# A change to a kernel

A Trainium2 kernel in raw Bass. Each change is traced through the code before it is run; then its result is given, and at the end why.

## The inputs

From the reference program:

~~~python
kernel_name = 'mk_adj_resnorm_d1_adj_r2_fb550d'
_drawn_inputs = setup_inputs
def setup_inputs(seed: int=0):
    np.random.seed(seed)
    _w = jnp.asarray
    def _rec_inputs():
        import jax
        import jax.numpy as jnp
        _gk = jax.random.key(seed)
        x = 7.22e-05 + 1 * jax.random.normal(jax.random.fold_in(_gk, 1), (2048, 512), jnp.float32)
        _w = (1.0 + jnp.arange(2048, dtype=jnp.float32)) ** (-0.5)
        _w = _w / _w.mean()
        _pij = jnp.clip(0.000976562 * _w[:, None] * _w[None, :], 0.0, 1.0)
        _a = jax.random.uniform(jax.random.fold_in(_gk, 2), (2048, 2048)) < _pij
        _a = jnp.logical_or(_a, jnp.swapaxes(_a, -1, -2))
        _a = jnp.logical_or(_a, jnp.eye(2048, dtype=bool))
        _af = _a.astype(jnp.float32)
        _d = jnp.maximum(_af.sum(-1), 1.0) ** (-0.5)
        _af = _af * _d[..., :, None] * _d[..., None, :]
        adj = _af
        return (x, adj)
    x, adj = _rec_inputs()
    def _L0_gnn_setup():
        import jax, jax.numpy as jnp
        import numpy as np
        N = 4096
        D = 512
        def adjacent_mat(adj):
            adj = adj + jnp.eye(adj.shape[0], dtype=adj.dtype)
            deg = jnp.sum(adj, axis=1)
            dinv = jnp.where(deg > 0, deg ** (-0.5), 0.0).astype(adj.dtype)
            return dinv[:, None] * adj * dinv[None, :]
        key = jax.random.key(seed)
        k1, k2 = jax.random.split(key)
        x = jax.random.normal(k1, (N, D), dtype=jnp.float32)
        Coefficient2 = 1e-08 * jnp.ones((N, N), dtype=jnp.float32)
        A = jax.random.uniform(k2, (N, N), dtype=jnp.float32)
        return {'x': x, 'Coefficient2': Coefficient2, 'A': A}
    _L0_gnn_all = _L0_gnn_setup()
    _L0_gnn_in = {k: v for k, v in _L0_gnn_all.items() if k in ()}
    del _L0_gnn_all
    return {'x': x, 'adj': adj}
def setup_inputs(seed=0):
    import zlib
    import numpy as np
    out = dict(_drawn_inputs(seed))
    spreads = {}
    factors = {}
    for name, (base, spread) in spreads.items():
        noise = np.random.default_rng([zlib.crc32(name.encode()), seed]).standard_normal(out[name].shape)
        drawn = base * np.exp(spread * noise) if base else spread * noise
        out[name] = jnp.asarray(drawn.astype(out[name].dtype))
    for name, factor in factors.items():
        out[name] = (out[name] * factor).astype(out[name].dtype)
    return out
~~~

## The kernel

This version passes the check below.

~~~python
def build(nc, x, adj, out):
    from contextlib import ExitStack
    import concourse.bass as bass
    from concourse import mybir
    F32, F32R = mybir.dt.float32, mybir.dt.float32r
    ALU = mybir.AluOpType
    ACT = mybir.ActivationFunctionType
    AXIS = mybir.AxisListType
    P = 128
    N, D = x.shape
    NB = N // P
    G = 4
    NR = NB - G
    CB = 4
    NC = NB // CB
    S = 32
    NS = P // S
    SLOTS = 6
    KEPT = 4
    HALVED = 5
    F = 4
    PANEL = NB * P * F
    LOT = G * P * F
    EPS = 1e-5
    TINY = 1e-30
    REST = [3, 2, 1] + list(range(NR - 1, G - 1, -1))
    MADE = list(range(NR, NB)) + [0] + REST
    GROUPS = [3, 0, 2, 1]
    a_rows = adj.rearrange("(b p) (n c) -> b p n c", p=P, c=P)
    a_cols = adj.rearrange("(k p) (m c) -> m p k c", p=P, c=P)
    a_strips = adj.rearrange("(m q u) (g s c) -> m s q u g c", u=NS, q=S, s=NS, c=P)
    x_rows = x.rearrange("(b p) d -> b p d", p=P)
    out_rows = out.rearrange("(b p) d -> b p d", p=P)
    ctx = ExitStack()
    with ctx:
        place = [1152]
        def at(name, shape, dt, offset):
            return nc.alloc_sbuf_tensor_at(name, shape, dt, offset=offset)
        def room(size):
            offset = place[0]
            place[0] += -(-size // 32) * 32
            return offset
        def sb(name, shape, dt):
            size = F
            for n in shape[1:]:
                size *= n
            return at(name, shape, dt, room(size))
        def sem(name):
            return ctx.enter_context(nc.semaphore(name))
        u_hi = sb("u_hi", [P, NB, D], F32R)
        u_lo_at = room(NB * D * F)
        u_lo = at("u_lo", [P, NB, D], F32R, u_lo_at)
        u_x = at("u_x", [P, NB, D], F32, u_lo_at)
        store_at = room((NR - 1) * PANEL)
        store = at("store", [P, NB, NR - 1, P], F32, store_at)
        store_lo = at("store_lo", [P, NB, NR - 1, P], F32R, store_at)
        w_hi_at = room(2 * PANEL)
        w_hi = at("w_hi", [P, 2, NB, P], F32R, w_hi_at)
        early_at = place[0]
        col_slots = [sb(f"col_slot{j}", [P, NB - 2 - j, P], F32) for j in range(3)]
        c0_at = room(PANEL)
        c0 = at("c0", [P, NB, P], F32, c0_at)
        c0_lo = at("c0_lo", [P, NB, P], F32R, c0_at)
        col_acc = sb("col_acc", [P, NB - 1, P], F32)
        lots_at = room(KEPT * 2 * LOT)
        lots_s, lots_r = [[at(f"lots_{name}{j}", [P, n, 2, G, P], dt, where) for j, (n, where) in
                           enumerate(((KEPT, lots_at), (SLOTS - KEPT, w_hi_at + PANEL)))]
                          for name, dt in (("s", F32), ("r", F32R))]
        w_next = at("w_next", [P, NB, P], F32R, early_at)
        x_res = at("x_res", [P, 2, D], F32, early_at)
        y_out = at("y_out", [P, 2, D], F32, early_at + 2 * D * F)
        z3_at = early_at + PANEL
        z0_at = z3_at + 2 * CB * D * F
        z_raw_at = z0_at + 2 * CB * D * F
        z_raw = at("z_raw", [P, 2, 2, D], F32R, z_raw_at)
        assert z_raw_at + 2 * 2 * D * F <= place[0]
        def panel(p, of=store):
            return of[:, :, p - 1]
        z_early = {g: at(f"z{g}", [P, 2, CB, D], F32R, where) for g, where in ((3, z3_at), (0, z0_at))}
        z_panels = {2: 2, 1: 10}
        strips = [panel(p).rearrange("p (u g) c -> p u g c", u=NS) for p in (1, 9)]
        turned = [panel(p) for p in (8, 7)]
        w2_lo = [panel(p, store_lo) for p in (6, 5)]
        def z_tile(g, h, t):
            if g in z_early:
                return z_early[g][:, h, t]
            k, p = 4 * t + 2 * h, z_panels[g]
            return store_lo[:, k:k + 2, p - 1:p + 1].rearrange("p k m c -> p k (m c)")
        def z_strip(g, part, t):
            if g in z_early:
                return z_early[g][part:part + S, :, t]
            p = z_panels[g]
            return store_lo[part:part + S, 4 * t:4 * t + 4, p - 1:p + 1].rearrange("p k m c -> p k (m c)")
        ident = sb("ident", [P, P], F32)
        ident2 = sb("ident2", [P, P], F32)
        ones = sb("ones", [P, 1], F32)
        mhalf = sb("mhalf", [P, 1], F32)
        part_sum = sb("part_sum", [P, NB, 5], F32)
        row_sum = sb("row_sum", [P, NB], F32)
        deg = sb("deg", [P, NB], F32)
        deg_pos = sb("deg_pos", [P, NB], F32)
        deg_safe = sb("deg_safe", [P, NB], F32)
        deg_pow = sb("deg_pow", [P, NB], F32)
        dinv = sb("dinv", [P, NB], F32)
        dinv_half = sb("dinv_half", [P, NB], F32)
        stats = sb("stats", [P, 2, 6], F32)
        mean_var = sb("mean_var", [P, 2, 2], F32)
        var_eps = sb("var_eps", [P, 2], F32)
        rstd = sb("rstd", [P, 2], F32)
        ps = ctx.enter_context(nc.psum_tensor("ps", [P, 8, CB * P], F32))
        acc_last = [ps[:, m] for m in range(G)]
        acc_first = ps[:, G]
        idle = ps[:, G + 1, 0:P]
        csum = ps[:, G + 1]
        tp = [ps[:, n].rearrange("p (b c) -> p b c", c=P) for n in (G + 2, G + 3)]
        parked = [ps[:, m].rearrange("p (b c) -> p b c", c=P) for m in range(G)]
        acc_rest = [ps[:, G + 3], csum, ps[:, G + 2], ps[:, 0]]
        acc2 = [ps[:, 1], ps[:, 2]]
        s_const = sem("constants_made")
        s_ident = sem("ident_made")
        s_in = [sem(f"step_loaded{k}") for k in range(NB)]
        s_half = [sem(f"step_half_loaded{k}") for k in range(1, HALVED)]
        s_in0 = [sem(f"step0_half_loaded{h}") for h in range(2)]
        s_x = [sem(f"x_loaded{k}") for k in range(NB)]
        s_tc = sem("cols_transposed")
        s_add = sem("row_chunk_added")
        s_c0 = sem("col0_chunk_added")
        s_d0 = sem("col0_diag_added")
        s_diag = sem("store_diag_added")
        s_diagl = sem("lot_diag_added")
        s_tm = sem("row_mirrored_in_psum")
        s_mir = sem("mirror_stored")
        s_mhi = sem("corner_hi_ready")
        s_mlo = sem("corner_lo_ready")
        s_near = sem("next_col_acc_made")
        s_ca = sem("last_col_acc_made")
        s_cb = sem("col_acc_made")
        s_ones = sem("col_sum_in_psum")
        s_rsum = sem("row_summed")
        s_deg = sem("deg_made")
        s_safe = sem("deg_safe_made")
        s_pos = sem("deg_pos_made")
        s_pow = sem("deg_pow_made")
        s_dinv = sem("dinv_made")
        s_dhalf = sem("dinv_half_made")
        s_uh = sem("u_hi_ready")
        s_ul = sem("u_lo_ready")
        s_whi = sem("lot_hi_ready")
        s_wlo = sem("lot_lo_ready")
        s_p0hi = sem("panel0_hi_ready")
        s_p0lo = sem("panel0_lo_ready")
        s_prod = sem("step_multiplied")
        s_hi = sem("rest_hi_ready")
        s_lo = sem("rest_lo_ready")
        s_mm = sem("rest_panel_done")
        s_zh = sem("z_hi_ready")
        s_zl = sem("z_lo_ready")
        s_zstrip = [sem(f"z_in_strips{j}") for j in range(2)]
        s_row2 = [sem(f"strips_loaded{j}") for j in range(2)]
        s_at = sem("strips_turned")
        s_hi2 = sem("hi2_ready")
        s_lo2 = sem("lo2_ready")
        s_mm2 = sem("panel2_done")
        s_xres = [sem(f"xres_loaded{j}") for j in range(2)]
        s_res = sem("residual_added")
        s_stat = sem("stats_made")
        s_var = sem("var_made")
        s_veps = sem("var_eps_made")
        s_rstd = sem("rstd_made")
        s_y = sem("y_normalised")
        s_out = [sem(f"out_stored{j}") for j in range(2)]
        block = ctx.enter_context(nc.Block())
        def slot_of(k):
            return KEPT + k if k < SLOTS - KEPT else k % KEPT
        def lot(k, lots, part):
            j = slot_of(k)
            return lots[0][:, j, part] if j < KEPT else lots[1][:, j - KEPT, part]
        def lot_sum(k):
            return lot(k, lots_s, 0)
        def lot_lo(k):
            return lot(k, lots_r, 0)
        def lot_hi(k):
            return lot(k, lots_r, 1)
        def row(k, b0, b1):
            if b1 == 1:
                return c0[:, 0:1]
            if b0 >= NR:
                return lot_sum(k)[:, b0 - NR:b1 - NR]
            return store[:, k, b0 - 1:b1 - 1]
        def col(k, b0, b1):
            return c0[:, b0:b1] if k == 0 else col_slots[(k - 1) % 3][:, b0 - k - 1:b1 - k - 1]
        def chunks_of(k):
            if k == 0:
                return [(0, 1), (1, 5), (5, 9), (9, NR), (NR, NB)]
            return [(b, min(b + CB, NR)) for b in range(k, NR, CB)] + [(max(k, NR), NB)]
        def chunk_at(k):
            return sum(len(chunks_of(j)) for j in range(k))
        def mirrors_of(k):
            parts = [(i, max(b0, k + 1), b1) for i, (b0, b1) in enumerate(chunks_of(k)) if b1 > k + 1]
            return parts[-1:] + parts[:-1]
        def mirror_at(k):
            return sum(len(mirrors_of(j)) for j in range(1, min(k, NR)))
        MIRRORS = mirror_at(NR)
        FIRST = chunks_of(0)[1:]
        FIRST = [(0, FIRST[0][1])] + FIRST[1:]
        def first_group(k):
            return next(n for n, (b0, b1) in enumerate(FIRST) if b0 <= k < b1)
        def near_chunk(k):
            return chunk_at(k) + next(i for i, (b0, b1) in enumerate(chunks_of(k)) if b0 <= k + 1 < b1) + 1
        def last_part(k):
            return (max(k + 2, NR), NB) if k + 2 < NB else None
        def main_part(k):
            return (k + 2, NR) if k + 2 < NR else None
        def last_parts(k):
            return sum(last_part(j) is not None for j in range(k))
        def main_parts(k):
            return sum(main_part(j) is not None for j in range(k))
        def done_by(k):
            if k < 2 or k >= NR:
                return (G + 1) * max(k, 0)
            return (G + 1) * k - (1 if k == 2 else 2 if k == 3 else 3 if k < 8 else G + 1)
        def bank_of(k, i):
            return i % 2 if k < 2 else 0
        def hi_of(n):
            return w_next if n == 1 else w_hi[:, (n + 1) % 2 if n == 0 else n % 2]
        def w_hi2(j):
            return w_hi[:, 1 - j]
        def place_of(m):
            return S * (m % CB), m // CB
        def z_before(n):
            return 64 * (n // 2)
        @block.sync
        def _(sp):
            def load_first():
                h = 9
                sp.dma_start(c0[:, 1:h], a_cols[0, :, 1:h]).then_inc(s_in0[0], 16)
                sp.dma_start(c0[:, 0:1], a_rows[0, :, 0:1]).then_inc(s_in0[0], 16)
                sp.dma_start(store[:, 0, 0:h - 1], a_rows[0, :, 1:h]).then_inc(s_in0[0], 16)
                sp.dma_start(c0[:, h:NB], a_cols[0, :, h:NB]).then_inc(s_in0[1], 16)
                sp.dma_start(store[:, 0, h - 1:NR - 1], a_rows[0, :, h:NR]).then_inc(s_in0[1], 16)
                sp.dma_start(lot_sum(0), a_rows[0, :, NR:NB]).then_inc(s_in0[1], 16)
                sp.dma_start(u_x[:, 0], x_rows[0]).then_inc(s_x[0], 16)
            def load_step(k):
                early = s_half[k - 1] if k < HALVED else s_in[k]
                if k < NR:
                    sp.dma_start(store[:, k, k - 1:NR - 1], a_rows[k, :, k:NR]).then_inc(early, 16)
                if k < NB - 1:
                    if k > 3:
                        sp.wait_ge(s_tc, chunk_at(k - 2))
                    b = k + 2 * CB if k < HALVED else NB
                    sp.dma_start(col(k, k + 1, b), a_cols[k, :, k + 1:b]).then_inc(early, 16)
                    if b < NB:
                        sp.dma_start(col(k, b, NB), a_cols[k, :, b:NB]).then_inc(s_in[k], 16)
                if k >= SLOTS:
                    sp.wait_ge(s_prod, k - KEPT + 1)
                b = max(k, NR)
                sp.dma_start(lot_sum(k)[:, b - NR:G], a_rows[k, :, b:NB]).then_inc(s_in[k], 16)
                sp.dma_start(u_x[:, k], x_rows[k]).then_inc(s_x[k], 16)
            def z_to_strips(n):
                part, g = place_of(MADE[n])
                sp.wait_ge(s_zl, n + 1)
                for t in (0, 2, 1, 3):
                    sp.dma_start(z_strip(g, part, t).bitcast(F32),
                                 z_raw[S * t:S * t + S, n % 2].bitcast(F32)).then_inc(s_zstrip[n % 2], 16)
            def load_strips(q, j):
                for s in (0, 2, 1, 3):
                    sp.dma_start(strips[j][S * s:S * s + S], a_strips[q, s]).then_inc(s_row2[j], 16)
            load_first()
            for k in range(1, NB):
                load_step(k)
            for n in range(NB):
                z_to_strips(n)
                if n == 7:
                    sp.wait_ge(s_mm, 3)
                    load_strips(0, 0)
                if n == 10:
                    sp.wait_ge(s_mm, 6)
                    load_strips(1, 1)
                if n == 12:
                    for j in range(2):
                        sp.dma_start(x_res[:, j], x_rows[j]).then_inc(s_xres[j], 16)
            def next_panel(q, j):
                sp.wait_ge(s_at, NC * (q + 1))
                load_strips(q + 2, j)
                sp.wait_ge(s_res, q + 1)
                sp.dma_start(x_res[:, j], x_rows[q + 2]).then_inc(s_xres[j], 16)
                store_out(q, j)
            def store_out(q, j):
                sp.wait_ge(s_y, q + 1)
                sp.dma_start(out_rows[q], y_out[:, j]).then_inc(s_out[j], 16)
            with sp.Fori(0, NB // 2 - 1) as i:
                for j in range(2):
                    next_panel(2 * i + j, j)
            for j in range(2):
                store_out(NB - 2 + j, j)
            for j in range(2):
                sp.wait_ge(s_out[j], 16 * (NB // 2))
        @block.gpsimd
        def _(pool):
            nc.gpsimd.memset(ones[:], 1.0).then_inc(s_const, 1)
            nc.gpsimd.memset(ident[:], 0.0).then_inc(s_const, 1)
            nc.gpsimd.memset(ident2[:], 0.0).then_inc(s_const, 1)
            nc.gpsimd.memset(mhalf[:], -0.5).then_inc(s_const, 1)
            nc.gpsimd.memset(col_acc[:], 0.0).then_inc(s_const, 1)
            pool.wait_ge(s_const, 5)
            for t, v in ((ident, 1.0), (ident2, 2.0)):
                nc.gpsimd.affine_select(out=t[:], in_=t[:], compare_op=ALU.not_equal, fill=v, base=0,
                                        pattern=[[-1, P]], channel_multiplier=1).then_inc(s_ident, 1)
            pool.wait_ge(s_ident, 2)
            def accumulate(k, b0, b1, signal):
                nc.gpsimd.tensor_tensor(col_acc[:, b0 - 1:b1 - 1], col_acc[:, b0 - 1:b1 - 1], row(k, b0, b1),
                                        ALU.add).then_inc(signal, 1)
            def invert_root(k):
                pool.wait_ge(s_safe, k + 1)
                nc.gpsimd.tensor_tensor(deg_pow[:, k:k + 1], deg_safe[:, k:k + 1], mhalf[:],
                                        ALU.pow).then_inc(s_pow, 1)
                pool.wait_ge(s_pow, k + 1)
                pool.wait_ge(s_pos, k + 1)
                nc.gpsimd.tensor_tensor(dinv[:, k:k + 1], deg_pow[:, k:k + 1], deg_pos[:, k:k + 1],
                                        ALU.mult).then_inc(s_dinv, 1)
            for k in range(NB):
                if k == 0:
                    pool.wait_ge(s_add, near_chunk(0))
                    accumulate(0, 1, 2, s_near)
                invert_root(k)
                if main_part(k):
                    pool.wait_ge(s_ul, k + 1)
                    pool.wait_ge(s_wlo, k + 1)
                    accumulate(k, *main_part(k), s_cb)
                if k + 1 < NB - 1:
                    pool.wait_ge(s_add, near_chunk(k + 1))
                    pool.wait_ge(s_ca, last_parts(k + 1))
                    pool.wait_ge(s_cb, main_parts(k + 1))
                    accumulate(k + 1, k + 2, k + 3, s_near)
                if 1 <= k < NR:
                    diag = store[:, k, k - 1]
                    nc.gpsimd.tensor_tensor(diag, diag, ident2[:], ALU.add).then_inc(s_diag, 1)
            def rstd_of(q, j):
                pool.wait_ge(s_veps, q + 1)
                nc.gpsimd.tensor_tensor(rstd[:, j:j + 1], var_eps[:, j:j + 1], mhalf[:], ALU.pow).then_inc(s_rstd, 1)
            with pool.Fori(0, NB // 2) as i:
                for j in range(2):
                    rstd_of(2 * i + j, j)
        @block.tensor
        def _(pe):
            def passes(out_, hi, lo, mov_hi, mov_lo, first, last):
                nc.tensor.matmul(out_, hi, mov_hi, start=first, stop=False)
                nc.tensor.matmul(out_, hi, mov_lo, start=False, stop=False)
                return nc.tensor.matmul(out_, lo, mov_hi, start=False, stop=last)
            def first_step():
                for i, (b0, b1) in enumerate(chunks_of(0)):
                    if i in (0, 3):
                        pe.wait_ge(s_in0[i // 3], 48)
                    if i >= 2:
                        pe.wait_ge(s_add, i - 1)
                    for b in range(b0, b1):
                        if i:
                            nc.tensor.transpose(parked[i - 1][:, b - b0], row(0, b, b + 1)[:, 0], ident[:])
                    for b in range(b0, b1):
                        last = nc.tensor.transpose(tp[i % 2][:, b - b0], c0[:, b], ident[:])
                    last.then_inc(s_tc, 1)
            def transpose_cols(k, i, b0, b1):
                pe.wait_ge(s_add, chunk_at(k) + i - (k == 1 and i > 0))
                if k > NR + 1:
                    pe.wait_ge(s_mlo, k - 1 - NR)
                for b in range(b0, b1):
                    src = row(k, b, b + 1) if b == k else col(k, b, b + 1)
                    last = nc.tensor.transpose(tp[bank_of(k, i)][:, b - b0], src[:, 0], ident[:])
                last.then_inc(s_tc, 1)
            def mirror(k, n, i, b0, b1):
                pe.wait_ge(s_add, chunk_at(k) + i + 1)
                if n:
                    pe.wait_ge(s_mir, n)
                for b in range(b0, b1):
                    last = nc.tensor.transpose(tp[1][:, b - b0], row(k, b, b + 1)[:, 0], ident[:])
                last.then_inc(s_tm, 1)
            def mirror_corner(k):
                pe.wait_ge(s_diagl, k - NR + 1)
                pe.wait_ge(s_add, chunk_at(k + 2))
                for b in range(k + 1, NB):
                    last = nc.tensor.transpose(tp[0][:, b - k - 1], row(k, b, b + 1)[:, 0], ident[:])
                last.then_inc(s_tm, 1)
            def col_sums(k):
                pe.wait_ge(s_near, k)
                pe.wait_ge(s_deg, k)
                nc.tensor.matmul(csum[:, k:k + 1], col_acc[:, k - 1], ones[:], start=True, stop=True).then_inc(s_ones, 1)
            def multiply_unit(k, m):
                if m == 0:
                    pe.wait_ge(s_ul, k + 1)
                    pe.wait_ge(s_wlo, k + 1)
                    if k > NR:
                        pe.wait_ge(s_mlo, k - NR)
                if m < G:
                    if k == 0:
                        pe.wait_ge(s_c0, m + 1)
                    last = passes(acc_last[m], lot_hi(k)[:, m], lot_lo(k)[:, m], u_hi[:, k], u_lo[:, k],
                                  k == 0, k == NB - 1)
                else:
                    pe.wait_ge(s_p0lo, first_group(k) + 1)
                    last = passes(acc_first, w_hi[:, 0, k], c0_lo[:, k], u_hi[:, k], u_lo[:, k],
                                  k == 0, k == NB - 1)
                    last.then_inc(s_prod, 1)
            def multiply_rest(n, tiles):
                p = REST[n]
                for t in tiles:
                    if n == 0 and t == 0:
                        pe.wait_ge(s_mir, MIRRORS)
                    if t % CB == 0:
                        pe.wait_ge(s_lo, NC * n + t // CB + 1)
                    last = passes(acc_rest[n % 4], hi_of(n)[:, t], store_lo[:, t, p - 1], u_hi[:, t], u_lo[:, t],
                                  t == 0, t == NB - 1)
                if t == NB - 1:
                    last.then_inc(s_mm, 1)
            def keep_busy(n):
                for _ in range(n):
                    nc.tensor.transpose(idle, ident[:], ident[:])
            pe.wait_ge(s_ident, 2)
            keep_busy(20)
            first_step()
            keep_busy(36)
            units = [(j, m) for j in range(NB) for m in range(G + 1)]
            for k in range(1, NB):
                cols_left = list(enumerate(chunks_of(k)))
                mirrors_left = [(mirror_at(k - 1) + n, m) for n, m in enumerate(mirrors_of(k - 1))] if 2 <= k <= NR else []
                units_left = units[done_by(k - 1):done_by(k)]
                if k < HALVED:
                    pe.wait_ge(s_half[k - 1], 32)
                else:
                    pe.wait_ge(s_in[k], 16 * ((k < NR) + (k < NB - 1) + 1))
                if k > NR:
                    t = CB * (k - NR - 1)
                    cols_left = []
                    transpose_cols(k, 0, *chunks_of(k)[0])
                    col_sums(k)
                    multiply_rest(0, [t])
                    mirror_corner(k - 1)
                    multiply_rest(0, range(t + 1, t + CB))
                first = k <= NR
                while cols_left or mirrors_left or units_left:
                    if cols_left:
                        i, (b0, b1) = cols_left.pop(0)
                        if k < HALVED and i == 2:
                            pe.wait_ge(s_in[k], 32)
                        transpose_cols(k, i, b0, b1)
                    if mirrors_left:
                        n, (i, b0, b1) = mirrors_left.pop(0)
                        mirror(k - 1, n, i, b0, b1)
                    if units_left and (units_left[0][0] < k - 1 or k == 1 or not cols_left and not mirrors_left):
                        multiply_unit(*units_left.pop(0))
                    if first:
                        col_sums(k)
                        first = False
            multiply_rest(0, range(CB * (NB - NR - 1), NB - 1))
            for unit in units[done_by(NB - 1):]:
                multiply_unit(*unit)
            multiply_rest(0, range(NB - 1, NB))
            for n in range(1, len(REST)):
                if n == 2:
                    pe.wait_ge(s_mlo, G - 1)
                elif n > 2:
                    pe.wait_ge(s_zl, n + 2 if n > 3 else 1)
                multiply_rest(n, range(NB))
            def multiply2(q, j, ready=lambda i: None):
                for i, g in enumerate(GROUPS):
                    ready(i)
                    pe.wait_ge(s_lo2, NC * q + i + 1)
                    for t in range(CB):
                        last = passes(acc2[j], w_hi2(j)[:, CB * g + t], w2_lo[j][:, CB * g + t],
                                      z_tile(g, 0, t), z_tile(g, 1, t),
                                      i == 0 and t == 0, i == NC - 1 and t == CB - 1)
                last.then_inc(s_mm2, 1)
            def z_ready(i):
                for j in range(2):
                    pe.wait_ge(s_zstrip[j], 128 * (i + 1))
            multiply2(0, 0, z_ready)
            multiply2(1, 1)
            with pe.Fori(1, NB // 2) as i:
                for j in range(2):
                    q = 2 * i + j
                    pe.wait_ge(s_res, q - 1)
                    multiply2(q, j)
        @block.scalar
        def _(act):
            def lot_high(k):
                if k < NR:
                    act.wait_ge(s_add, chunk_at(k + 1))
                else:
                    act.wait_ge(s_diagl, k - NR + 1)
                b = max(k, NR) - NR
                nc.scalar.activation(lot_hi(k)[:, b:G], lot_sum(k)[:, b:G], ACT.Copy).then_inc(s_whi, 1)
            def store_mirrors(k, n0, n1):
                for n, (i, b0, b1) in list(enumerate(mirrors_of(k)))[n0:n1]:
                    act.wait_ge(s_tm, mirror_at(k) + n + 1)
                    nc.scalar.activation(store[:, b0:b1, k - 1], tp[1][:, 0:b1 - b0], ACT.Copy).then_inc(s_mir, 1)
            def corner_high(k):
                act.wait_ge(s_tm, MIRRORS + k - NR + 1)
                act.wait_ge(s_prod, NB - KEPT)
                j = slot_of(k + 1)
                nc.scalar.activation(lots_r[0][:, j:j + NB - 1 - k, 1, k - NR], tp[0][:, 0:NB - 1 - k],
                                     ACT.Copy).then_inc(s_mhi, 1)
            def first_high(n):
                act.wait_ge(s_c0, n + 1)
                if n == 0:
                    act.wait_ge(s_d0, 1)
                b0, b1 = FIRST[n]
                nc.scalar.activation(w_hi[:, 0, b0:b1], c0[:, b0:b1], ACT.Copy).then_inc(s_p0hi, 1)
            def u_high(k):
                act.wait_ge(s_x[k], 16)
                act.wait_ge(s_dinv, k + 1)
                nc.scalar.activation(u_hi[:, k], u_x[:, k], ACT.Copy, scale=dinv[:, k:k + 1]).then_inc(s_uh, 1)
            def rest_high(n, cs=range(NC)):
                if n == 0:
                    act.wait_ge(s_prod, SLOTS - KEPT)
                elif n == 1:
                    act.wait_ge(s_tc, chunk_at(NB))
                elif n == 2:
                    act.wait_ge(s_prod, NB)
                else:
                    act.wait_ge(s_mm, n - 1 if n > 3 else 1)
                act.wait_ge(s_mir, mirror_at(REST[0] + 1) if n == 0 else MIRRORS)
                act.wait_ge(s_diag, REST[0] if n == 0 else NR - 1)
                for c in cs:
                    nc.scalar.activation(hi_of(n)[:, CB * c:CB * c + CB], store[:, CB * c:CB * c + CB, REST[n] - 1],
                                         ACT.Copy).then_inc(s_hi, 1)
            def z_high(n, src):
                m = MADE[n]
                if n >= 2:
                    act.wait_ge(s_zstrip[n % 2], z_before(n))
                nc.scalar.activation(z_raw[:, n % 2, 0], src, ACT.Copy, scale=dinv_half[:, m:m + 1]).then_inc(s_zh, 1)
            def z_rest(n):
                act.wait_ge(s_mm, n + 1)
                z_high(G + 1 + n, acc_rest[n % 4])
            for k in range(NB):
                if 1 <= k - 1 < NR:
                    store_mirrors(k - 1, 0, 1)
                if 2 <= k <= NR:
                    u_high(k - 1)
                if 1 <= k - 1 < NR:
                    store_mirrors(k - 1, 1, NC)
                if k > NR:
                    corner_high(k - 1)
                lot_high(k)
                if k == 0 or k >= NR:
                    u_high(k)
                if k < len(FIRST):
                    first_high(k)
                if NR - NC <= k < NR:
                    rest_high(0, range(k - NR + NC, k - NR + NC + 1))
            rest_high(1)
            act.wait_ge(s_prod, NB)
            act.wait_ge(s_dhalf, 1)
            z_high(0, acc_last[0])
            z_high(1, acc_last[1])
            rest_high(2)
            z_high(2, acc_last[2])
            z_high(3, acc_last[3])
            z_high(4, acc_first)
            z_rest(0)
            rest_high(3)
            z_rest(1)
            for n in range(2, len(REST) - 2):
                z_rest(n)
                rest_high(n + 2)
            def high2(q, j):
                act.wait_ge(s_mm2, q - 1)
                high2_chunks(q, j)
            def high2_chunks(q, j):
                for i, g in enumerate(GROUPS):
                    act.wait_ge(s_at, NC * q + i + 1)
                    nc.scalar.activation(w_hi2(j)[:, CB * g:CB * g + CB], turned[j][:, CB * g:CB * g + CB],
                                         ACT.Copy).then_inc(s_hi2, 1)
            z_rest(len(REST) - 2)
            high2_chunks(0, 0)
            z_rest(len(REST) - 1)
            high2_chunks(1, 1)
            with act.Fori(1, NB // 2) as i:
                for j in range(2):
                    high2(2 * i + j, j)
        @block.vector
        def _(dve):
            def add_chunk(k, i, b0, b1):
                dve.wait_ge(s_tc, chunk_at(k) + i + 1)
                w = row(k, b0, b1)
                bank = tp[bank_of(k, i)]
                nc.vector.scalar_tensor_tensor(w, bank[:, 0:b1 - b0], 1.0, w, ALU.mult, ALU.add,
                                               accum_out=part_sum[:, k, i:i + 1]).then_inc(s_add, 1)
            def degrees(k):
                n = len(chunks_of(k))
                dve.wait_ge(s_add, chunk_at(k + 1))
                if n > 1:
                    nc.vector.tensor_reduce(row_sum[:, k:k + 1], part_sum[:, k, 0:n], AXIS.X, ALU.add).then_inc(s_rsum, 1)
                else:
                    nc.vector.tensor_scalar(row_sum[:, k:k + 1], part_sum[:, k, 0:1], 1.0, None, ALU.mult).then_inc(s_rsum, 1)
                dve.wait_ge(s_rsum, k + 1)
                if k == 0:
                    nc.vector.tensor_scalar(deg[:, 0:1], row_sum[:, 0:1], 0.5, None, ALU.mult).then_inc(s_deg, 1)
                else:
                    dve.wait_ge(s_ones, k)
                    nc.vector.tensor_scalar(deg[:, k:k + 1], csum[:, k:k + 1], row_sum[:, k:k + 1], 0.5, ALU.add,
                                            ALU.mult).then_inc(s_deg, 1)
                dve.wait_ge(s_deg, k + 1)
                nc.vector.tensor_scalar(deg_safe[:, k:k + 1], deg[:, k:k + 1], 1.0, TINY, ALU.add,
                                        ALU.max).then_inc(s_safe, 1)
                nc.vector.tensor_scalar(deg_pos[:, k:k + 1], deg[:, k:k + 1], -1.0, None, ALU.is_gt).then_inc(s_pos, 1)
            def sum_lot(k):
                b0, b1 = last_part(k)
                nc.vector.tensor_tensor(col_acc[:, b0 - 1:b1 - 1], col_acc[:, b0 - 1:b1 - 1], row(k, b0, b1),
                                        ALU.add).then_inc(s_ca, 1)
            def add_col0(n):
                b0, b1 = chunks_of(0)[n + 1]
                nc.vector.tensor_tensor(c0[:, b0:b1], parked[n][:, 0:b1 - b0], c0[:, b0:b1], ALU.add).then_inc(s_c0, 1)
            def first_low(n):
                dve.wait_ge(s_p0hi, n + 1)
                b0, b1 = FIRST[n]
                nc.vector.tensor_tensor(c0_lo[:, b0:b1], c0[:, b0:b1], w_hi[:, 0, b0:b1], ALU.subtract).then_inc(s_p0lo, 1)
            def lot_low(k):
                dve.wait_ge(s_whi, k + 1)
                dve.wait_ge(s_ca, last_parts(k + 1))
                if k + 1 >= NR:
                    dve.wait_ge(s_near, min(k + 1, NB - 1))
                if 1 <= k < NR:
                    dve.wait_ge(s_tm, mirror_at(k) + 1)
                elif NR <= k < NB - 1:
                    dve.wait_ge(s_tm, MIRRORS + k - NR + 1)
                b = max(k, NR) - NR
                nc.vector.tensor_tensor(lot_lo(k)[:, b:G], lot_sum(k)[:, b:G], lot_hi(k)[:, b:G],
                                        ALU.subtract).then_inc(s_wlo, 1)
            def corner_low(k):
                dve.wait_ge(s_mhi, k - NR + 1)
                j = slot_of(k + 1)
                slots = slice(j, j + NB - 1 - k)
                nc.vector.tensor_tensor(lots_r[0][:, slots, 0, k - NR], tp[0][:, 0:NB - 1 - k],
                                        lots_r[0][:, slots, 1, k - NR], ALU.subtract).then_inc(s_mlo, 1)
            def u_low(k):
                dve.wait_ge(s_uh, k + 1)
                nc.vector.scalar_tensor_tensor(u_lo[:, k], u_x[:, k], dinv[:, k:k + 1], u_hi[:, k],
                                               ALU.mult, ALU.subtract).then_inc(s_ul, 1)
            def rest_low(n, cs=range(NC)):
                dve.wait_ge(s_cb, main_parts(REST[0] if n == 0 else NB))
                dve.wait_ge(s_near, REST[0] if n == 0 else NB - 1)
                for c in cs:
                    dve.wait_ge(s_hi, NC * n + c + 1)
                    tiles = slice(CB * c, CB * c + CB)
                    nc.vector.tensor_tensor(store_lo[:, tiles, REST[n] - 1], store[:, tiles, REST[n] - 1],
                                            hi_of(n)[:, tiles], ALU.subtract).then_inc(s_lo, 1)
            def z_low(n, src):
                m = MADE[n]
                dve.wait_ge(s_zh, n + 1)
                nc.vector.scalar_tensor_tensor(z_raw[:, n % 2, 1], src, dinv_half[:, m:m + 1], z_raw[:, n % 2, 0],
                                               ALU.mult, ALU.subtract).then_inc(s_zl, 1)
            dve.wait_ge(s_const, 5)
            dve.wait_ge(s_ident, 2)
            for k in range(NB):
                n = len(chunks_of(k))
                for i, (b0, b1) in enumerate(chunks_of(k)):
                    add_chunk(k, i, b0, b1)
                    if k == 1 and i == 0:
                        first_low(0)
                    if 2 <= k < NR and i == 0:
                        lot_low(k - 1)
                    if 2 <= k < NR and i == 1:
                        u_low(k - 1)
                degrees(k)
                if k == 0:
                    nc.vector.tensor_tensor(c0[:, 0], c0[:, 0], ident2[:], ALU.add).then_inc(s_d0, 1)
                if last_part(k):
                    if k >= 1:
                        dve.wait_ge(s_ca, last_parts(k))
                    sum_lot(k)
                if k == 0:
                    lot_low(0)
                    u_low(0)
                    for n in range(len(FIRST)):
                        add_col0(n)
                if k >= NR and last_part(k):
                    dve.wait_ge(s_ca, last_parts(k + 1))
                if NR <= k < NB - 1:
                    dve.wait_ge(s_near, k + 1)
                if k >= NR:
                    diag = lot_sum(k)[:, k - NR]
                    nc.vector.tensor_tensor(diag, diag, ident2[:], ALU.add).then_inc(s_diagl, 1)
                if k > NR:
                    corner_low(k - 1)
                if k >= NR:
                    lot_low(k - 1)
                if k == NR:
                    u_low(k - 1)
                if k >= NR:
                    u_low(k)
                if 2 <= k <= len(FIRST):
                    first_low(k - 1)
                if NR - NC <= k < NR:
                    rest_low(0, range(k - NR + NC, k - NR + NC + 1))
            lot_low(NB - 1)
            nc.vector.tensor_scalar(dinv_half[:], dinv[:], 0.5, None, ALU.mult).then_inc(s_dhalf, 1)
            rest_low(1)
            z_low(0, acc_last[0])
            z_low(1, acc_last[1])
            rest_low(2)
            z_low(2, acc_last[2])
            z_low(3, acc_last[3])
            z_low(4, acc_first)
            def z_rest(n):
                z_low(G + 1 + n, acc_rest[n % 4])
            def turn(q, i, j):
                g = GROUPS[i]
                nc.vector.transpose(turned[j][:, CB * g:CB * g + CB].rearrange("p t (q u) -> p u t q", u=NS),
                                    strips[j][:, :, g].rearrange("p u (t b) -> p u t b", b=S)).then_inc(s_at, 1)
            def low2(q, i, j):
                dve.wait_ge(s_hi2, NC * q + i + 1)
                tiles = slice(CB * GROUPS[i], CB * GROUPS[i] + CB)
                nc.vector.tensor_tensor(w2_lo[j][:, tiles], turned[j][:, tiles], w_hi2(j)[:, tiles],
                                        ALU.subtract).then_inc(s_lo2, 1)
            z_rest(0)
            rest_low(3)
            z_rest(1)
            for n in range(2, len(REST) - 2):
                z_rest(n)
                rest_low(n + 2)
                if n >= len(REST) - 4:
                    q = n - (len(REST) - 4)
                    dve.wait_ge(s_row2[q], 64)
                    dve.wait_ge(s_mm, n + 1)
                    for i in range(NC):
                        turn(q, i, q)
            z_rest(len(REST) - 2)
            for i in range(NC):
                low2(0, i, 0)
            z_rest(len(REST) - 1)
            for i in range(NC):
                low2(1, i, 1)
            def panel2(q, i, j):
                dve.wait_ge(s_row2[j], 64 * i + 64)
                dve.wait_ge(s_lo2, NC * (q - 1))
                turn(q, 0, j)
                dve.wait_ge(s_mm2, q - 1)
                for c in range(1, NC):
                    turn(q, c, j)
                    low2(q, c - 1, j)
                low2(q, NC - 1, j)
            def finish(q, i, j, again):
                dve.wait_ge(s_xres[j], 16 * i + 16)
                if again:
                    dve.wait_ge(s_out[j], 16 * i)
                dve.wait_ge(s_mm2, q + 1)
                nc.vector.tensor_tensor(y_out[:, j], acc2[j], x_res[:, j], ALU.add).then_inc(s_res, 1)
                dve.wait_ge(s_res, q + 1)
                nc.vector.bn_stats(stats[:, j], y_out[:, j]).then_inc(s_stat, 1)
                dve.wait_ge(s_ident, 2)
                dve.wait_ge(s_stat, q + 1)
                nc.vector.bn_aggr(mean_var[:, j], stats[:, j]).then_inc(s_var, 1)
                dve.wait_ge(s_var, q + 1)
                nc.vector.tensor_scalar(var_eps[:, j:j + 1], mean_var[:, j, 1:2], EPS, None,
                                        ALU.add).then_inc(s_veps, 1)
                dve.wait_ge(s_rstd, q + 1)
                nc.vector.tensor_scalar(y_out[:, j], y_out[:, j], mean_var[:, j, 0:1], rstd[:, j:j + 1],
                                        ALU.subtract, ALU.mult).then_inc(s_y, 1)
            finish(0, 0, 0, False)
            panel2(2, 1, 0)
            finish(1, 0, 1, False)
            with dve.Fori(1, NB // 2 - 1) as i:
                for j in range(2):
                    q = 2 * i + j
                    panel2(q + 1, i + j, 1 - j)
                    finish(q, i, j, True)
            panel2(NB - 1, NB // 2 - 1, 1)
            finish(NB - 2, NB // 2 - 1, 0, True)
            finish(NB - 1, NB // 2 - 1, 1, True)
def kernel(x, adj):
    import numpy as np
    import concourse.bacc as bacc
    from concourse import mybir
    from concourse.bass_utils import run_bass_kernel_spmd
    nc = bacc.Bacc("TRN2", target_bir_lowering=False, num_devices=1, dynamic_dma_scratch_size=1024)
    arrays = {"x": np.ascontiguousarray(x), "adj": np.ascontiguousarray(adj)}
    aps = [nc.dram_tensor(n, a.shape, mybir.dt.float32, kind="ExternalInput").ap() for n, a in arrays.items()]
    out = nc.dram_tensor("out", arrays["x"].shape, mybir.dt.float32, kind="ExternalOutput").ap()
    build(nc, *aps, out)
    return run_bass_kernel_spmd(nc, [arrays], core_ids=[0]).results[0]["out"]
~~~

## The check

Each version is built for the chip and then run in the instruction-level simulator with its race detector on. The run must end, and the outputs must be finite and agree with the reference within bounds. A version can fail by a data race, a semaphore race, a deadlock, NaN or inf, wrong values, a read of memory that it has not written, or a refusal by the build. The simulator fills memory that was never written with NaN and refuses most reads of bytes that still belong to an earlier tile. The race detector takes semaphore waits and drains, with what follows from them, as order. Queue order serves between TensorE's matmuls and transposes, except in the row-tile case below; on another engine it does not order a compute instruction's write after an earlier compute instruction's read, whatever the distance. It also counts as data races, when nothing orders them, two engines on one PSUM bank and 32-partition quadrant, reads included; two matmuls from different row tiles of one tiling mode into one bank and quadrant; and two Pool instructions in which different Q7 cores both read or both write the same 16 partitions, the cores being counted from each operand's start partition. A wait on an engine's compute instruction covers its earlier compute instructions. Most reads of SBUF or PSUM bytes last written under another tensor's name are refused, padding included.

## Change 1, to the kernel above

~~~diff
--- before.py
+++ after.py
@@ -96,6 +96,7 @@
         ones = sb("ones", [P, 1], F32)
         mhalf = sb("mhalf", [P, 1], F32)
         part_sum = sb("part_sum", [P, NB, 5], F32)
+        csum_s = sb("csum_s", [P, NB], F32)
         row_sum = sb("row_sum", [P, NB], F32)
         deg = sb("deg", [P, NB], F32)
         deg_pos = sb("deg_pos", [P, NB], F32)
@@ -111,10 +112,11 @@
         acc_last = [ps[:, m] for m in range(G)]
         acc_first = ps[:, G]
         idle = ps[:, G + 1, 0:P]
-        csum = ps[:, G + 1]
+        csum = ps[:, G + 1, (CB - 1) * P:]
         tp = [ps[:, n].rearrange("p (b c) -> p b c", c=P) for n in (G + 2, G + 3)]
+        tm = ps[:, G + 1].rearrange("p (b c) -> p b c", c=P)
         parked = [ps[:, m].rearrange("p (b c) -> p b c", c=P) for m in range(G)]
-        acc_rest = [ps[:, G + 3], csum, ps[:, G + 2], ps[:, 0]]
+        acc_rest = [ps[:, G + 3], ps[:, G + 1], ps[:, G + 2], ps[:, 0]]
         acc2 = [ps[:, 1], ps[:, 2]]
         s_const = sem("constants_made")
         s_ident = sem("ident_made")
@@ -136,6 +138,7 @@
         s_ca = sem("last_col_acc_made")
         s_cb = sem("col_acc_made")
         s_ones = sem("col_sum_in_psum")
+        s_csr = sem("col_sum_stored")
         s_rsum = sem("row_summed")
         s_deg = sem("deg_made")
         s_safe = sem("deg_safe_made")
@@ -196,8 +199,10 @@
         def chunk_at(k):
             return sum(len(chunks_of(j)) for j in range(k))
         def mirrors_of(k):
-            parts = [(i, max(b0, k + 1), b1) for i, (b0, b1) in enumerate(chunks_of(k)) if b1 > k + 1]
-            return parts[-1:] + parts[:-1]
+            ends = [(max(b - CB + 1, k + 1), b) for b in range(NB, k + 1, 1 - CB)]
+            return [(next(i for i, (c0, c1) in enumerate(chunks_of(k)) if c0 < b1 <= c1), b0, b1) for b0, b1 in ends]
+        def lot_mirrored(k):
+            return mirror_at(k) + sum(b1 > NR for _, _, b1 in mirrors_of(k))
         def mirror_at(k):
             return sum(len(mirrors_of(j)) for j in range(1, min(k, NR)))
         MIRRORS = mirror_at(NR)
@@ -220,7 +225,7 @@
                 return (G + 1) * max(k, 0)
             return (G + 1) * k - (1 if k == 2 else 2 if k == 3 else 3 if k < 8 else G + 1)
         def bank_of(k, i):
-            return i % 2 if k < 2 else 0
+            return (chunk_at(k) + i) % 2 if k < NR else 0
         def hi_of(n):
             return w_next if n == 1 else w_hi[:, (n + 1) % 2 if n == 0 else n % 2]
         def w_hi2(j):
@@ -360,19 +365,23 @@
                         last = nc.tensor.transpose(tp[i % 2][:, b - b0], c0[:, b], ident[:])
                     last.then_inc(s_tc, 1)
             def transpose_cols(k, i, b0, b1):
-                pe.wait_ge(s_add, chunk_at(k) + i - (k == 1 and i > 0))
+                pe.wait_ge(s_add, chunk_at(k) + i - (k < NR))
                 if k > NR + 1:
                     pe.wait_ge(s_mlo, k - 1 - NR)
                 for b in range(b0, b1):
                     src = row(k, b, b + 1) if b == k else col(k, b, b + 1)
                     last = nc.tensor.transpose(tp[bank_of(k, i)][:, b - b0], src[:, 0], ident[:])
                 last.then_inc(s_tc, 1)
-            def mirror(k, n, i, b0, b1):
+            def mirror(k, n, i, b0, b1, with_sums):
                 pe.wait_ge(s_add, chunk_at(k) + i + 1)
                 if n:
                     pe.wait_ge(s_mir, n)
+                if with_sums:
+                    col_sums(k + 1)
+                else:
+                    pe.wait_ge(s_csr, k + (n > mirror_at(k)))
                 for b in range(b0, b1):
-                    last = nc.tensor.transpose(tp[1][:, b - b0], row(k, b, b + 1)[:, 0], ident[:])
+                    last = nc.tensor.transpose(tm[:, b - b0], row(k, b, b + 1)[:, 0], ident[:])
                 last.then_inc(s_tm, 1)
             def mirror_corner(k):
                 pe.wait_ge(s_diagl, k - NR + 1)
@@ -382,7 +391,7 @@
                 last.then_inc(s_tm, 1)
             def col_sums(k):
                 pe.wait_ge(s_near, k)
-                pe.wait_ge(s_deg, k)
+                pe.wait_ge(s_csr, k - 1)
                 nc.tensor.matmul(csum[:, k:k + 1], col_acc[:, k - 1], ones[:], start=True, stop=True).then_inc(s_ones, 1)
             def multiply_unit(k, m):
                 if m == 0:
@@ -435,7 +444,7 @@
                     multiply_rest(0, [t])
                     mirror_corner(k - 1)
                     multiply_rest(0, range(t + 1, t + CB))
-                first = k <= NR
+                first = k == 1
                 while cols_left or mirrors_left or units_left:
                     if cols_left:
                         i, (b0, b1) = cols_left.pop(0)
@@ -444,7 +453,7 @@
                         transpose_cols(k, i, b0, b1)
                     if mirrors_left:
                         n, (i, b0, b1) = mirrors_left.pop(0)
-                        mirror(k - 1, n, i, b0, b1)
+                        mirror(k - 1, n, i, b0, b1, n == mirror_at(k - 1) + 1)
                     if units_left and (units_left[0][0] < k - 1 or k == 1 or not cols_left and not mirrors_left):
                         multiply_unit(*units_left.pop(0))
                     if first:
@@ -491,7 +500,10 @@
             def store_mirrors(k, n0, n1):
                 for n, (i, b0, b1) in list(enumerate(mirrors_of(k)))[n0:n1]:
                     act.wait_ge(s_tm, mirror_at(k) + n + 1)
-                    nc.scalar.activation(store[:, b0:b1, k - 1], tp[1][:, 0:b1 - b0], ACT.Copy).then_inc(s_mir, 1)
+                    nc.scalar.activation(store[:, b0:b1, k - 1], tm[:, 0:b1 - b0], ACT.Copy).then_inc(s_mir, 1)
+            def store_sums(k):
+                act.wait_ge(s_ones, k)
+                nc.scalar.activation(csum_s[:, k:k + 1], csum[:, k:k + 1], ACT.Copy).then_inc(s_csr, 1)
             def corner_high(k):
                 act.wait_ge(s_tm, MIRRORS + k - NR + 1)
                 act.wait_ge(s_prod, NB - KEPT)
@@ -536,7 +548,11 @@
                 if 2 <= k <= NR:
                     u_high(k - 1)
                 if 1 <= k - 1 < NR:
-                    store_mirrors(k - 1, 1, NC)
+                    store_mirrors(k - 1, 1, 2)
+                if k >= 1:
+                    store_sums(k)
+                if 1 <= k - 1 < NR:
+                    store_mirrors(k - 1, 2, NB)
                 if k > NR:
                     corner_high(k - 1)
                 lot_high(k)
@@ -595,8 +611,8 @@
                 if k == 0:
                     nc.vector.tensor_scalar(deg[:, 0:1], row_sum[:, 0:1], 0.5, None, ALU.mult).then_inc(s_deg, 1)
                 else:
-                    dve.wait_ge(s_ones, k)
-                    nc.vector.tensor_scalar(deg[:, k:k + 1], csum[:, k:k + 1], row_sum[:, k:k + 1], 0.5, ALU.add,
+                    dve.wait_ge(s_csr, k)
+                    nc.vector.tensor_scalar(deg[:, k:k + 1], csum_s[:, k:k + 1], row_sum[:, k:k + 1], 0.5, ALU.add,
                                             ALU.mult).then_inc(s_deg, 1)
                 dve.wait_ge(s_deg, k + 1)
                 nc.vector.tensor_scalar(deg_safe[:, k:k + 1], deg[:, k:k + 1], 1.0, TINY, ALU.add,
@@ -619,7 +635,7 @@
                 if k + 1 >= NR:
                     dve.wait_ge(s_near, min(k + 1, NB - 1))
                 if 1 <= k < NR:
-                    dve.wait_ge(s_tm, mirror_at(k) + 1)
+                    dve.wait_ge(s_tm, lot_mirrored(k))
                 elif NR <= k < NB - 1:
                     dve.wait_ge(s_tm, MIRRORS + k - NR + 1)
                 b = max(k, NR) - NR
@@ -657,9 +673,9 @@
                     if k == 1 and i == 0:
                         first_low(0)
                     if 2 <= k < NR and i == 0:
+                        u_low(k - 1)
+                    if 2 <= k < NR and i == 1:
                         lot_low(k - 1)
-                    if 2 <= k < NR and i == 1:
-                        u_low(k - 1)
                 degrees(k)
                 if k == 0:
                     nc.vector.tensor_tensor(c0[:, 0], c0[:, 0], ident2[:], ALU.add).then_inc(s_d0, 1)
~~~

### Trace

1. The hunks, in order.
- New SBUF `csum_s` [128,16] fp32, 64 bytes per partition.
- `csum` becomes columns 384.. of bank 5. New `tm` covers the whole of bank 5. `acc_rest[1]` stays bank 5.
- New semaphore `s_csr`.
- `mirrors_of` is regrouped in threes from the top. New `lot_mirrored`.
- `bank_of` alternates banks 6 and 7 (`tp[0]`, `tp[1]`) by global chunk number for k<12.
- The `s_add` wait in `transpose_cols` is one lower for k=2..11 and for k=1 at i=0; for k=1 at i>0 it is unchanged.
- `mirror` writes `tm`, and calls `col_sums` or waits on `s_csr`.
- `col_sums` waits on `s_csr` instead of `s_deg`.
- The `col_sums` call under `first` remains only for k=1. The second mirror group carries it for k=2..12.
- ACT `store_mirrors` reads `tm`. New `store_sums` copies `csum` to `csum_s`.
- DVE `degrees` reads `csum_s` after `s_csr`.
- `lot_low` waits on `lot_mirrored(k)`.
- `u_low` and `lot_low` swap places.

2. Constants: NB=16, NR=12, G=4, CB=4, NC=4. Chunk counts: k=0 has 5; k=1..3 have 4; k=4..7 have 3; k=8..11 have 2; k=12..15 have 1. `chunk_at`: 1→5, 2→9, 4→17, 8→29, 11→35, 12→37, 13→38, 14→39.

3. Mirror groups: `range(16, k+1, -3)`. k=1 gives (13,16),(10,13),(7,10),(4,7),(2,4). k=11 gives (13,16),(12,13). Every k in 1..11 has at least two groups, so `col_sums(k+1)` is issued once for each of 2..12. k=1 comes from `first`, and 13..15 from the `k > NR` branch, so `s_ones` counts 1..15 in order. A group has at most 3 blocks, columns 0..383, clear of `csum`. The index `i` is the chunk holding block b1-1. Group (10,13) also reads blocks of earlier chunks, which the cumulative `s_add` count covers. The first group needs the last chunk of step k, which DVE adds without help from step k+1.

4. `lot_mirrored`: groups with b1>12 are b1=16 and 13, the first two, so the value is `mirror_at(k)+2`. The overwrite of `lot_sum` by `lot_lo` follows both PE reads.

5. Bank 5, PE writes against ACT reads. Group n waits `s_mir` ≥ n, so all earlier stores are complete. First group of mirror k waits `s_csr` ≥ k, which covers `store_sums(k)`. Second group: `col_sums(k+1)` waits `s_csr` ≥ k, writes, then the transposes follow. `store_sums(k+1)` waits only `s_ones`, but ACT issues it after `store_mirrors(k,1,2)`, whose `s_tm` wait covers those transposes. Third and later groups wait `s_csr` ≥ k+1. The matmul with `start=True` clears only written-bits; the Trainium skill, "PSUM — Partial Sum Buffer", states the data stays, and nothing accumulates here.

6. Edges of bank 5. k=1: `col_sums(1)` follows `keep_busy` on PE. `store_sums(1)` waits `s_ones` ≥ 1, which covers the idle transposes. k=13: `col_sums(13)` waits `s_csr` ≥ 12. `store_sums(12)` follows the last mirror store on ACT, and a wait on it covers the earlier ones. `multiply_rest(1)` writes bank 5 after `multiply_unit(15,·)`, which waits `s_ul` ≥ 16. That follows `dinv` 15, `deg` 15 and `s_csr` ≥ 15. Bank 5 closes.

7. Banks 6 and 7 for k<12. Global chunk c goes to bank c%2 and waits `s_add` ≥ c-1, which means chunk c-2 has been read. That chunk is the previous user of the bank. Step 0 used `tp[i % 2]`, equal to `bank_of(0,i)`. Chunk 5 (k=1, i=0) goes to bank 7 and waits `s_add` ≥ 4, covering chunk 3. Chunk 36 (k=11, i=1) goes to `tp[0]`. Chunk 37 (k=12) goes to `tp[0]` and waits `s_add` ≥ 37, which covers chunk 36. The diagonal source `row(k,k,k+1)` is read by PE before `add_chunk`, ordered by `s_tc`.

8. Does `multiply_rest(0)` on bank 7 meet the read of chunk 35? It starts at k=13, after `transpose_cols(13)` waited `s_add` ≥ 38. Closed.

9. Column slots. SP waits `s_tc` ≥ `chunk_at(k-2)` before reloading, and the counts of `s_tc` are unchanged.

10. What did the dropped `s_deg` wait and the lowered `s_add` wait also order? `col_acc[:, k-1]` is last written by Pool's `accumulate(k-1,k,k+1,s_near)`, which itself waits `s_ca` and `s_cb`. `s_near` ≥ k remains in `col_sums`. `mirror_corner` keeps `s_add` ≥ `chunk_at(k+2)` for `tp[0]`. DVE no longer reads bank 5 in `degrees`. `csum_s[:,k]` is written once by ACT before `s_csr` ≥ k.

11. Deadlock test, step k in 2..11. PE order: col0, mirror0, unit, col1, mirror1 with sums, and so on. DVE order: add0, `u_low(k-1)`, add1, `lot_low(k-1)`, add2. ACT order: store0, `u_high(k-1)`, store1, `store_sums(k)`.
- `u_low(k-1)` needs `u_high(k-1)`, which needs store0, so mirror0, and `dinv` k-1, from `degrees(k-1)`. Pool reaches `invert_root(k-1)` after `accumulate(k-1,k,k+1,s_near)`, which waits `near_chunk(k-1)` and step k-2's `s_ul` and `s_wlo`. All are earlier work.
- mirror1 waits `s_mir` for store0, and `s_near` ≥ k. Counting: k=0 gives 1; Pool trip j gives j+2. So count k comes in trip k-2, already passed.
- `lot_low(k-1)` needs mirror1, `s_whi` ≥ k from ACT trip k-1, and `s_near` ≥ k.

12. Units issued before mirror1. After mirror0 PE pops a unit when its step is below k-1. `done_by`: 1→5, 2→9, 3→13, 4→17, 7→32, 8→35, 11→50, 12→60. k=2: units 5..8 are step 1, so they are held until the lists are empty. k=3: unit 9 is (1,4), needing `s_p0lo` ≥ 1, given at k=1. k=4: (2,3),(2,4), then step 3 is held. k=8: units 32..34, step 6. k=9: units 35..39, step 7, needing `u_low(7)` and `lot_low(7)` from DVE trip 8, which needed only PE step 8. Held units of step k-1 run after mirror1, so `lot_low(k-1)` can complete. No cycle.

13. col2 waits add0 and col3 waits add1. add1 sits behind `u_low(k-1)`, resolved in step 11. Mirror2 waits `s_csr` ≥ k. `store_sums(k)` follows store1, with no DVE dependency. `degrees(k)` then proceeds. `lot_high(k)` waits for all adds of k, which PE's column transposes supply.

14. k=12. PE: col0, mirror0 (k=11, waits `s_csr` ≥ 11), unit (10,0), mirror1 with `col_sums(12)`, then the remaining units. DVE: add, `degrees(12)` waits `s_csr` ≥ 12. ACT: store0, `u_high(11)`, store1, `store_sums(12)`. `s_near` ≥ 12 comes in Pool trip 10. After `degrees`, DVE waits `s_near` ≥ 13 from Pool trip 11, where `main_part(11)` is None (13<12 false), so no wait on `u_low(11)`. k=13: ACT runs `store_sums(13)`, then `corner_high(12)`, matching PE's `col_sums(13)`, then `mirror_corner(12)`. `corner_high` waits `s_prod` ≥ 12, from step 12's units.

15. `rest_high(0,·)` waits `mirror_at(4)`, computed from the new groups. Each chunk c runs in trip 8+c. Mirror writes `store[:, b0:b1, k-1]` still cover blocks k+1..15. Store writes and Pool's accumulate reads `store[:, k, …]` still touch different elements, by row or by panel index, as the groups cover the same blocks. The swap leaves `lot_low(k-1)` in trips with i=1, which exists for all k in 2..11.

16. Legality: an ACT copy from PSUM fp32 to SBUF fp32, one column, aligned. A `tensor_scalar` on SBUF with a pointer scalar from partition 0. One more semaphore, below the 256 on the core, of which some are reserved. SBUF grows 64 bytes; the printed blocks sum to about 1+32+32+88+16+19.5+8+7.5+16 = 220 KiB. In bytes: 1152+65536+90112+16384+19968+8192+7680+16384 = 225408. Small tiles: 1024+64+320+64+448+64+32+32+32 = 2080. Total 227488, under 229376.

17. No fault follows from the steps. The riskiest new access is `store_sums(k)` reading bank 5 beside the mirror transposes. It is closed before by the `s_tm` wait in `store_mirrors(k - 1, 1, 2)` and after by `pe.wait_ge(s_csr, k + (n > mirror_at(k)))`. The forecast is a pass.

Verdict before the run: it passes the check (chance of passing: 80 in 100).

### Result

The version passed the check. It also gave the right result on a Trainium2 chip.

## Why change 1 passed

A near version failed with a data race:

~~~text
PsumBankConflict: PSUM bank conflict (core 0): DVE READ(ps) and the earlier PE WRITE(ps) both use PSUM bank 5, partitions 0-31, and nothing orders them: the earlier instruction is PE instruction #125 and engine DVE is only synchronized with PE instructions through #112.
Prior Instruction I-721 :  PE Matmult out=[dt.float32@ps_set+2816:[[4096, 128], [1, 128]]] in=[dt.float32@ident_71_set:[[128, 128], [1, 128]], dt.float32@lots_s1_62_set+1408:[[2048, 128], [1, 128]]] start_tensor_calc=True stop_tensor_calc=True is_transpose=True tile_size=(128, 128) tile_position=(0, 0)  update:S[row_mirrored_in_psum]++1
[cut]
~~~

From that version to this one:

~~~diff
--- before.py
+++ after.py
@@ -97,4 +97,5 @@
         mhalf = sb("mhalf", [P, 1], F32)
         part_sum = sb("part_sum", [P, NB, 5], F32)
+        csum_s = sb("csum_s", [P, NB], F32)
         row_sum = sb("row_sum", [P, NB], F32)
         deg = sb("deg", [P, NB], F32)
@@ -138,4 +139,5 @@
         s_cb = sem("col_acc_made")
         s_ones = sem("col_sum_in_psum")
+        s_csr = sem("col_sum_stored")
         s_rsum = sem("row_summed")
         s_deg = sem("deg_made")
@@ -371,8 +373,12 @@
                     last = nc.tensor.transpose(tp[bank_of(k, i)][:, b - b0], src[:, 0], ident[:])
                 last.then_inc(s_tc, 1)
-            def mirror(k, n, i, b0, b1):
+            def mirror(k, n, i, b0, b1, with_sums):
                 pe.wait_ge(s_add, chunk_at(k) + i + 1)
                 if n:
                     pe.wait_ge(s_mir, n)
+                if with_sums:
+                    col_sums(k + 1)
+                else:
+                    pe.wait_ge(s_csr, k + (n > mirror_at(k)))
                 for b in range(b0, b1):
                     last = nc.tensor.transpose(tm[:, b - b0], row(k, b, b + 1)[:, 0], ident[:])
@@ -386,5 +392,5 @@
             def col_sums(k):
                 pe.wait_ge(s_near, k)
-                pe.wait_ge(s_deg, k)
+                pe.wait_ge(s_csr, k - 1)
                 nc.tensor.matmul(csum[:, k:k + 1], col_acc[:, k - 1], ones[:], start=True, stop=True).then_inc(s_ones, 1)
             def multiply_unit(k, m):
@@ -439,5 +445,5 @@
                     mirror_corner(k - 1)
                     multiply_rest(0, range(t + 1, t + CB))
-                first = k <= NR
+                first = k == 1
                 while cols_left or mirrors_left or units_left:
                     if cols_left:
@@ -448,5 +454,5 @@
                     if mirrors_left:
                         n, (i, b0, b1) = mirrors_left.pop(0)
-                        mirror(k - 1, n, i, b0, b1)
+                        mirror(k - 1, n, i, b0, b1, n == mirror_at(k - 1) + 1)
                     if units_left and (units_left[0][0] < k - 1 or k == 1 or not cols_left and not mirrors_left):
                         multiply_unit(*units_left.pop(0))
@@ -496,4 +502,7 @@
                     act.wait_ge(s_tm, mirror_at(k) + n + 1)
                     nc.scalar.activation(store[:, b0:b1, k - 1], tm[:, 0:b1 - b0], ACT.Copy).then_inc(s_mir, 1)
+            def store_sums(k):
+                act.wait_ge(s_ones, k)
+                nc.scalar.activation(csum_s[:, k:k + 1], csum[:, k:k + 1], ACT.Copy).then_inc(s_csr, 1)
             def corner_high(k):
                 act.wait_ge(s_tm, MIRRORS + k - NR + 1)
@@ -540,5 +549,9 @@
                     u_high(k - 1)
                 if 1 <= k - 1 < NR:
-                    store_mirrors(k - 1, 1, NB)
+                    store_mirrors(k - 1, 1, 2)
+                if k >= 1:
+                    store_sums(k)
+                if 1 <= k - 1 < NR:
+                    store_mirrors(k - 1, 2, NB)
                 if k > NR:
                     corner_high(k - 1)
@@ -599,6 +612,6 @@
                     nc.vector.tensor_scalar(deg[:, 0:1], row_sum[:, 0:1], 0.5, None, ALU.mult).then_inc(s_deg, 1)
                 else:
-                    dve.wait_ge(s_ones, k)
-                    nc.vector.tensor_scalar(deg[:, k:k + 1], csum[:, k:k + 1], row_sum[:, k:k + 1], 0.5, ALU.add,
+                    dve.wait_ge(s_csr, k)
+                    nc.vector.tensor_scalar(deg[:, k:k + 1], csum_s[:, k:k + 1], row_sum[:, k:k + 1], 0.5, ALU.add,
                                             ALU.mult).then_inc(s_deg, 1)
                 dve.wait_ge(s_deg, k + 1)
~~~

The change moves the mirror transposes into `tm`, PSUM bank 5, which also holds `csum`. The columns are disjoint (`tm` 0..383, `csum` from 384), but the Trainium skill, "PSUM — Partial Sum Buffer", states that two engines on one bank and quadrant collide even at different addresses; the message applies that rule.

In the near version `degrees` read `csum[:, k:k + 1]` on DVE after `dve.wait_ge(s_ones, k)`, which covers PE only up to the `col_sums` matmul. The message names a later transpose out of `lots_s1`: offset 1408 is slot 1, block 3, so block 15 of step 1, and 2816 is bank 5, column 256. That ends the group (13,16), which in PE step 2 precedes `col_sums(2)`; the unnamed read is the one in `degrees(1)`: counted through the PE code, #112 is the last column transpose of step 1, the last PE work DVE waits for before `degrees(1)`, and #125 is the last transpose of this group. In the original kernel the mirrors went to `tp[1]`, another bank.

Here DVE reads `csum_s` in SBUF. ACT's `store_sums(k)` follows `store_mirrors(k - 1, 1, 2)`, whose `s_tm` wait covers the transposes issued behind `col_sums(k)`. Every group without sums, the first and the third onward, waits `pe.wait_ge(s_csr, k + (n > mirror_at(k)))`. For the group in the message that is `s_csr` ≥ 1, so it starts after `store_sums(1)` has finished.

The trace in hindsight. Step 5 decided it: it ordered the mirror transposes, `col_sums` and ACT's reads in bank 5 and named the `s_csr` wait whose absence the near version's conflict shows. Step 12 stands: `done_by(8)` and `done_by(9)` are 35 and 40, so k=9 issues units 35..39, of step 7. Step 16 stands: its 220 KiB and its byte total 227488 recount correctly. Step 11 is false in one detail: `lot_low(k - 1)` waits on `s_near` only from k=12 on (`if k + 1 >= NR`), so for k in 2..11 it has no such wait; the deadlock argument is unaffected. The run settles the deadlock and space questions.

To carry over. When a change moves PE output into a PSUM bank that another engine reads, list every access to that bank, whatever its columns, and check that each read is ordered against both the PE writes before it and those issued after it.
